# A change to a kernel

A Trainium2 kernel in Tile for eight cores. Each change is traced through the code before it is run; then its result is given, and at the end why.

## The inputs

From the reference program:

~~~python
kernel_name = 'mk_macaron_d1_jaxref_r8_d07b52'
~~~

The reference program's inputs, by name, type and shape, before any split over the cores:

~~~text
L0_attn_x: bfloat16 [4, 1024, 128]
L0_attn_w_qkv: bfloat16 [128, 384]
L0_attn_w_proj: bfloat16 [128, 128]
L0_ffn_router_w: bfloat16 [128, 14]
L0_ffn_rms_w: bfloat16 [14, 128]
L0_ffn_w1: bfloat16 [14, 128, 256]
L0_ffn_w2: bfloat16 [14, 256, 128]
L0_ffn_rms_w_s: bfloat16 [2, 128]
L0_ffn_w1_s: bfloat16 [2, 128, 256]
L0_ffn_w2_s: bfloat16 [2, 256, 128]
~~~

## The kernel

This version passes the check below.

~~~python
import math
import ml_dtypes
import numpy as np
import concourse.bass as bass
from concourse import mybir
from concourse.libnrt import PhysicalAddress, get_dma_mask_from_physical, logical_to_physical_core_id
F32 = mybir.dt.float32
BF16 = mybir.dt.bfloat16
U32 = mybir.dt.uint32
ACT = mybir.ActivationFunctionType
ALU = mybir.AluOpType
AX = mybir.AxisListType
EPS = 1e-5
RMS_EPS = 1.1920929e-07
GATE_EPS = 1e-9
NODE = 128
CHIP = 8
H, DH = 16, 8
SCALE = DH ** -0.5
def input_shard_spec():
    return {"L0_attn_x": (("core_a", "core_b"), None, None)}
def _bf(a):
    return np.asarray(a, np.float32).astype(ml_dtypes.bfloat16)
def _split3(v):
    v = np.asarray(v, np.float64)
    hi = _bf(v).astype(np.float64)
    mid = _bf(v - hi).astype(np.float64)
    lo = _bf(v - hi - mid).astype(np.float64)
    return hi, mid, lo
def _tables():
    slopes = np.array([2.0 ** (-0.5 * (i + 1)) for i in range(H)]) / SCALE
    hi, mid, lo = _split3(slopes)
    kc = np.zeros((2, 128, 8, 2, 64), np.float32)
    qc = np.zeros((2, 128, 512), np.float32)
    mk = np.zeros((2, 128, 64), np.float32)
    sc = np.zeros((128, 8), np.float32)
    u = np.arange(512)
    for par in range(2):
        tok_own = 2 * u + par
        tok_peer = 2 * u + 1 - par
        for r in range(4):
            for s, tok in enumerate((tok_own, tok_peer)):
                t2 = tok.reshape(8, 64)
                for j in range(3):
                    kc[par, 32 * r + 8 + j, :, s, :] = 8 * (t2 // 8)
                    kc[par, 32 * r + 11 + j, :, s, :] = t2 % 8
            for j in range(2):
                qc[par, 32 * r + 14 + j] = 128 * (u // 64) + 64
        w = np.arange(64)
        ktok = np.concatenate([2 * w + par, 2 * w + 1 - par])
        qtok = 2 * w + par
        mk[par] = (ktok[:, None] <= qtok[None, :])
    for g in range(4):
        for r in range(4):
            h = 4 * g + r
            for j in range(2):
                sc[32 * r + 8 + 3 * j, g] = hi[h]
                sc[32 * r + 9 + 3 * j, g] = mid[h]
                sc[32 * r + 10 + 3 * j, g] = lo[h]
                sc[32 * r + 14 + j, 4 + g] = -(hi, mid)[j][h]
    sel = np.zeros((128, 128), np.float32)
    for r in range(4):
        sel[32 * r + 8, 32 * r:32 * r + 32] = 1.0
    return kc.reshape(2, 128, 1024), qc, mk, sc, sel
def kernel(tc, ins, outs):
    nc = tc.nc
    x_in = ins["L0_attn_x"]
    out = outs[0]
    kc_np, qc_np, mk_np, sc_np, sel_np = _tables()
    kc_d = nc.inline_tensor(_bf(kc_np), name="kc_tab")
    qc_d = nc.inline_tensor(_bf(qc_np), name="qc_tab")
    mk_d = nc.inline_tensor(_bf(mk_np), name="mk_tab")
    sc_d = nc.inline_tensor(sc_np, name="sc_tab")
    sel_d = nc.inline_tensor(_bf(sel_np), name="sel_tab")
    idf_d = nc.inline_tensor(np.eye(128, dtype=np.float32), name="idf_tab")
    idb_d = nc.inline_tensor(_bf(np.eye(128)), name="idb_tab")
    misc_np = np.zeros((128, 24), np.float32)
    misc_np[:, 0:14] = np.arange(14)[None, :]
    misc_np[:, 16:18] = -0.5
    misc_np[:, 18:20] = -0.5
    misc_d = nc.inline_tensor(misc_np, name="misc_tab")
    gd = [nc.dram_tensor("gates_dram%d" % s, [14, 256], BF16) for s in range(2)]
    par = nc.sync.partition_id() % 2
    with (
        tc.sbuf_pool(name="const", bufs=1) as cp,
        tc.sbuf_pool(name="big", bufs=1) as bp,
        tc.sbuf_pool(name="work", bufs=2) as wp,
        tc.sbuf_pool(name="abuf", bufs=4) as ap_,
        tc.psum_pool(name="pz", bufs=2) as pz,
        tc.psum_pool(name="pacc", bufs=2) as pacc,
        tc.psum_pool(name="pm", bufs=2) as pm,
    ):
        xt = bp.tile([128, 4, 128], BF16, name="xt")
        xv = x_in[0].rearrange("(t p two) d -> two p t d", two=2, p=128)
        nc.sync.dma_start(xt[:], xv[bass.ds(par, 1)].squeeze(0))
        idf = cp.tile([128, 128], F32, name="idf")
        nc.scalar.dma_start(idf[:], idf_d[:])
        misc = cp.tile([128, 24], F32, name="misc")
        nc.scalar.dma_start(misc[:], misc_d[:])
        rw_b = cp.tile([128, 14], BF16, name="rw_b")
        nc.scalar.dma_start(rw_b[:], ins["L0_ffn_router_w"][:])
        rms_b = cp.tile([16, 128], BF16, name="rms_b")
        nc.sync.dma_start(rms_b[0:2, :], ins["L0_ffn_rms_w_s"][:])
        nc.sync.dma_start(rms_b[2:16, :], ins["L0_ffn_rms_w"][:])
        idb = cp.tile([128, 128], BF16, name="idb")
        nc.sync.dma_start(idb[:], idb_d[:])
        w1 = bp.tile([128, 16, 256], BF16, name="w1")
        w2 = bp.tile([128, 16, 2, 128], BF16, name="w2")
        nc.sync.dma_start(w1[:, 0:2], ins["L0_ffn_w1_s"][:].rearrange("e d f -> d e f"))
        nc.sync.dma_start(w2[:, 0:2], ins["L0_ffn_w2_s"][:].rearrange("e (p c) d -> p e c d", c=2))
        for a, b in ((0, 4), (4, 10), (10, 14)):
            nc.sync.dma_start(w1[:, 2 + a:2 + b], ins["L0_ffn_w1"][a:b].rearrange("e d f -> d e f"))
            nc.sync.dma_start(w2[:, 2 + a:2 + b], ins["L0_ffn_w2"][a:b].rearrange("e (p c) d -> p e c d", c=2))
        wqkv = bp.tile([128, 3, 4, 4, 8], BF16, name="wqkv")
        nc.sync.dma_start(wqkv[:], ins["L0_attn_w_qkv"][:].rearrange("d (t g r k) -> d t g r k", t=3, g=4, r=4))
        wpj = bp.tile([128, 4, 128], BF16, name="wpj")
        nc.gpsimd.memset(wpj[:], 0.0)
        wpv = ins["L0_attn_w_proj"][:].rearrange("(g r k) n -> r k g n", g=4, r=4)
        for r in range(4):
            nc.scalar.dma_start(wpj[32 * r:32 * r + 8], wpv[r])
        kc = bp.tile([128, 2, 512], BF16, name="kc")
        nc.sync.dma_start(kc[:], kc_d[:].rearrange("two p (s n) -> two p s n", s=2)[bass.ds(par, 1)].squeeze(0))
        qc = bp.tile([128, 512], BF16, name="qc")
        nc.sync.dma_start(qc[:], qc_d[:][bass.ds(par, 1)].squeeze(0))
        mk = cp.tile([128, 64], BF16, name="mk")
        nc.sync.dma_start(mk[:], mk_d[:][bass.ds(par, 1)].squeeze(0))
        sc = cp.tile([128, 8], F32, name="sc")
        nc.scalar.dma_start(sc[:], sc_d[:])
        sel = cp.tile([128, 128], BF16, name="sel")
        nc.scalar.dma_start(sel[:], sel_d[:])
        rw32 = cp.tile([128, 14], F32, name="rw32")
        nc.vector.tensor_copy(rw32[:], rw_b[:])
        rmp = pm.tile([128, 16], BF16, name="rmp", tag="m")
        nc.tensor.transpose(rmp[:], rms_b[:], idb[0:16, 0:16])
        rmsT = cp.tile([128, 16], F32, name="rmsT")
        nc.vector.tensor_copy(rmsT[:], rmp[:])
        w1s = bp.tile([128, 16, 256], BF16, name="w1s")
        for e in range(16):
            if e < 4:
                nc.vector.tensor_scalar(w1s[:, e], w1[:, e], rmsT[:, e:e + 1], None, ALU.mult)
            else:
                nc.gpsimd.tensor_scalar(w1s[:, e], w1[:, e], rmsT[:, e:e + 1], None, ALU.mult)
        wqa = bp.tile([128, 2, 4, 4, 32], BF16, name="wqa")
        nc.gpsimd.memset(wqa[:], 0.0)
        for t in range(2):
            nc.gpsimd.tensor_copy(wqa[:, t, :, :, 0:8], wqkv[:, t])
        vaug = bp.tile([128, 8, 16, 32], BF16, name="vaug")
        nc.gpsimd.memset(vaug[:], 1.0)
        hall = bp.tile([128, 2, 4, 2, 64], BF16, name="hall")
        hown = bp.tile([128, 2, 256], BF16, name="hown")
        hpeer = bp.tile([128, 2, 256], BF16, name="hpeer")
        kaug = [bp.tile([128, 2, 512], BF16, name="kaug%d" % g) for g in range(4)]
        qaug = [bp.tile([128, 512], BF16, name="qaug%d" % g) for g in range(4)]
        x1 = bp.tile([128, 4, 128], F32, name="x1")
        x2 = bp.tile([128, 4, 128], F32, name="x2")
        obuf = bp.tile([128, 4, 4, 2, 128], BF16, name="obuf")
        nc.vector.memset(obuf[:], 0.0)
        def ln_stats(src, s):
            mv = wp.tile([128, 2, 2], F32, name="mv")
            for t in range(2):
                st = wp.tile([128, 6], F32, name="st%d" % t)
                nc.vector.bn_stats(st[:], src[:, 2 * s + t])
                nc.vector.bn_aggr(mv[:, t], st[:])
            return mv
        def ffn_norm(src, s):
            mv = ln_stats(src, s)
            ab = wp.tile([128, 2, 2], F32, name="ab")
            nc.vector.tensor_scalar(ab[:, 0], mv[:, :, 1], EPS, None, ALU.add)
            nc.vector.tensor_scalar(ab[:, 1], mv[:, :, 1], 1.0 + RMS_EPS, RMS_EPS * EPS, ALU.mult, ALU.add)
            pw = wp.tile([128, 2, 2], F32, name="pw")
            nc.gpsimd.tensor_tensor(pw[:], ab[:], misc[:, 16:20].rearrange("p (a b) -> p a b", a=2), ALU.pow)
            xs = wp.tile([128, 2, 128], F32, name="xs")
            for t in range(2):
                nc.vector.tensor_scalar(xs[:, t], src[:, 2 * s + t], mv[:, t, 0:1], pw[:, 1, t:t + 1], ALU.subtract, ALU.mult)
            ir = wp.tile([128, 2], F32, name="ir")
            nc.vector.tensor_tensor(ir[:], pw[:, 0], ab[:, 1], ALU.mult)
            nc.vector.tensor_tensor(ir[:], ir[:], pw[:, 1], ALU.mult)
            tp = pm.tile([128, 2, 128], F32, name="tp", tag="m")
            for t in range(2):
                nc.tensor.transpose(tp[:, t], xs[:, t], idf[:])
            h16 = wp.tile([128, 256], BF16, name="h16")
            nc.vector.tensor_copy(h16[:], tp[:])
            h32 = wp.tile([128, 256], F32, name="h32")
            nc.scalar.copy(h32[:], tp[:])
            return h16, h32, ir
        def gates(h32, ir, s):
            lp = pm.tile([128, 2, 14], F32, name="lp", tag="m")
            for t in range(2):
                nc.tensor.matmul(lp[:, t], h32[:, 128 * t:128 * t + 128], rw32[:], start=True, stop=True)
            lg = wp.tile([128, 2, 14], F32, name="lg")
            nc.vector.tensor_tensor(lg[:], lp[:], ir[:].unsqueeze(2).to_broadcast([128, 2, 14]), ALU.mult)
            m8 = wp.tile([128, 2, 8], F32, name="m8")
            i8 = wp.tile([128, 2, 8], U32, name="i8")
            for t in range(2):
                nc.vector.max(m8[:, t], lg[:, t])
                nc.vector.max_index(i8[:, t], m8[:, t], lg[:, t])
            idx = wp.tile([128, 2, 2], F32, name="idx")
            nc.vector.tensor_copy(idx[:], i8[:, :, 0:2])
            ee = wp.tile([128, 2, 2, 14], F32, name="ee")
            d = wp.tile([128, 2, 14], F32, name="d")
            nc.vector.tensor_tensor(d[:], lg[:], m8[:, :, 0:1].to_broadcast([128, 2, 14]), ALU.subtract)
            th = wp.tile([128, 2, 14], F32, name="th")
            nc.scalar.activation(th[:], d[:], ACT.Tanh, scale=0.5)
            nc.vector.tensor_scalar(th[:], th[:], -1.0, 1.0, ALU.mult, ALU.add)
            rc = wp.tile([128, 2, 14], F32, name="rc")
            nc.vector.reciprocal(rc[:], th[:])
            nc.vector.tensor_scalar(ee[:, 0], rc[:], 2.0, -1.0, ALU.mult, ALU.add)
            io = misc[:, 0:14].unsqueeze(1).to_broadcast([128, 2, 14])
            o1 = wp.tile([128, 2, 14], F32, name="o1")
            o2 = wp.tile([128, 2, 14], F32, name="o2")
            nc.vector.tensor_tensor(o1[:], io, idx[:, :, 0:1].to_broadcast([128, 2, 14]), ALU.is_equal)
            nc.vector.tensor_tensor(o2[:], io, idx[:, :, 1:2].to_broadcast([128, 2, 14]), ALU.is_equal)
            nc.vector.tensor_tensor(o1[:], o1[:], o2[:], ALU.add)
            nc.vector.tensor_tensor(ee[:, 1], ee[:, 0], o1[:], ALU.mult)
            sm = wp.tile([128, 2, 2], F32, name="sm")
            nc.vector.tensor_reduce(sm[:], ee[:], AX.X, ALU.add)
            dn = wp.tile([128, 2], F32, name="dn")
            nc.vector.scalar_tensor_tensor(dn[:], sm[:, 0], GATE_EPS, sm[:, 1], ALU.mult, ALU.add)
            nc.vector.reciprocal(dn[:], dn[:])
            gt = wp.tile([128, 2, 14], F32, name="gt")
            nc.vector.tensor_tensor(gt[:], ee[:, 1], dn[:].unsqueeze(2).to_broadcast([128, 2, 14]), ALU.mult)
            gp = pm.tile([14, 2, 128], F32, name="gp", tag="m")
            for t in range(2):
                nc.tensor.transpose(gp[:, t], gt[:, t], idf[:])
            gT = wp.tile([14, 256], BF16, name="gT")
            nc.vector.tensor_copy(gT[:], gp[:])
            nc.sync.dma_start(gd[s][:], gT[:])
            G = wp.tile([128, 14, 256], BF16, name="G")
            nc.sync.dma_start(G[:, 0:6], gd[s][0:6].partition_broadcast(128))
            nc.sync.dma_start(G[:, 6:14], gd[s][6:14].partition_broadcast(128))
            return G
        def ffn(src, s, emit):
            h16, h32, ir = ffn_norm(src, s)
            G = gates(h32, ir, s)
            y = pacc.tile([128, 2, 128], F32, name="y", tag="acc")
            for k in range(8):
                z = pz.tile([128, 2, 2, 256], F32, name="z", tag="z")
                for e in range(2):
                    for c in range(2):
                        nc.tensor.matmul(z[:, e, c], w1s[:, 2 * k + e, c::2], h16[:], start=True, stop=True)
                a = ap_.tile([128, 2, 2, 256], BF16, name="a")
                nc.scalar.activation(a[:], z[:], ACT.Silu)
                if k:
                    a2 = ap_.tile([128, 2, 2, 256], BF16, name="a2")
                    gv = G[:, 2 * k - 2:2 * k].unsqueeze(2).to_broadcast([128, 2, 2, 256])
                    nc.vector.tensor_tensor(a2[:], a[:], gv, ALU.mult)
                    a = a2
                for t in range(2):
                    for e in range(2):
                        for c in range(2):
                            nc.tensor.matmul(
                                y[:, t], a[:, e, c, 128 * t:128 * t + 128], w2[:, 2 * k + e, c],
                                start=(k == 0 and t == 0 and e == 0 and c == 0), stop=(k == 7 and e == 1 and c == 1),
                                skip_group_check=True,
                            )
            emit(y)
        def attn_h(s):
            mv = ln_stats(x1, s)
            va = wp.tile([128, 2], F32, name="va")
            nc.vector.tensor_scalar(va[:], mv[:, :, 1], EPS, None, ALU.add)
            rs = wp.tile([128, 2], F32, name="rs")
            nc.gpsimd.tensor_tensor(rs[:], va[:], misc[:, 16:18], ALU.pow)
            hn = wp.tile([128, 2, 128], BF16, name="hn")
            for t in range(2):
                nc.vector.tensor_scalar(hn[:, t], x1[:, 2 * s + t], mv[:, t, 0:1], rs[:, t:t + 1], ALU.subtract, ALU.mult)
            tp = pm.tile([128, 256], BF16, name="tpb", tag="m")
            for t in range(2):
                nc.tensor.transpose(tp[:, 128 * t:128 * t + 128], hn[:, t], idb[:])
            nc.vector.tensor_copy(hown[:, s], tp[:])
            nc.gpsimd.tensor_copy(hall[:, s, :, 0], hown[:, s].rearrange("p (a n) -> p a n", a=4))
        def phys(logical):
            return logical_to_physical_core_id(logical, 0, trn_type="TRN2")
        def engines(src, dst, n, skip=0):
            free = get_dma_mask_from_physical(src, dst)
            got = [e for e in range(16) if free >> e & 1][skip:skip + n]
            assert len(got) == n, (src, dst, free)
            return sum(1 << e for e in got)
        def send_peer(cc, s):
            for arm in tc.SwitchCoreId([mybir.EngineType.Pool], n=NODE):
                me = arm.pa.phys
                base = arm.logical - arm.logical % CHIP
                peer = phys(base + ((arm.logical % CHIP) ^ 1))
                pa = PhysicalAddress.from_phys(peer)
                cc.remote_dma(
                    hpeer[:, s], hown[:, s], remote_sem=cc.sems[s], pid=pa.pnc, routing_id=pa.rid,
                    dma_engine_mask=engines(me, peer, 8),
                )
            cc.wait_inc(cc.sems[s], 8, acquire=[hpeer[:, s]])
        def send_root(cc, s, fin):
            for arm in tc.SwitchCoreId([mybir.EngineType.Pool], n=NODE):
                me = arm.pa.phys
                rank = arm.logical % CHIP
                root = phys(arm.logical - rank)
                pa = PhysicalAddress.from_phys(root)
                for t in range(2):
                    cc.remote_dma(
                        obuf[:, 2 * s + t, rank // 2, rank % 2], fin[:, t], remote_sem=cc.sems[2 + s], pid=pa.pnc, routing_id=pa.rid,
                        dma_engine_mask=engines(me, root, 4, 4 * t),
                    )
                if rank == 0:
                    cc.wait_inc(cc.sems[2 + s], 64, acquire=[obuf[:, 2 * s:2 * s + 2]])
        def qkv(s):
            nc.vector.tensor_copy(hall[:, s, :, 1], hpeer[:, s].rearrange("p (a n) -> p a n", a=4))
            for g in range(4):
                qp = pm.tile([128, 256], F32, name="qp", tag="m")
                nc.tensor.matmul(qp[:], wqa[:, 0, g].rearrange("d r k -> d (r k)"), hown[:, s], start=True, stop=True)
                nc.vector.scalar_tensor_tensor(qaug[g][:, 256 * s:256 * s + 256], qp[:], sc[:, g:g + 1], qc[:, 256 * s:256 * s + 256], ALU.add, ALU.add)
                kp = pm.tile([128, 512], F32, name="kp", tag="m")
                nc.tensor.matmul(kp[:], wqa[:, 1, g].rearrange("d r k -> d (r k)"), hall[:, s].rearrange("d a b n -> d (a b n)"), start=True, stop=True)
                nc.vector.scalar_tensor_tensor(kaug[g][:, s], kp[:], sc[:, 4 + g:5 + g], kc[:, s], ALU.add, ALU.add)
            vp = pm.tile([128, 4, 128], F32, name="vp", tag="m")
            for b in range(4):
                nc.tensor.matmul(vp[:, b], hall[:, s, b].rearrange("d a n -> d (a n)"), wqkv[:, 2].rearrange("d g r k -> d (g r k)"), start=True, stop=True)
            for b in range(4):
                nc.vector.tensor_copy(vaug[:, 4 * s + b, :, 0:8], vp[:, b].rearrange("p (h k) -> p h k", k=8))
        UNITS = (
            [[(0, 0, 256), (1, 64, 192), (3, 192, 64)], [(2, 128, 128)]],
            [[(0, 0, 256), (1, 0, 256)], [(2, 0, 256), (3, 0, 256)], [(4, 0, 256), (5, 64, 192), (7, 192, 64)], [(6, 128, 128)]],
        )
        def attn(s):
            oT = []
            for g in range(4):
                acc = pacc.tile([128, 256], F32, name="acc", tag="acc")
                nparts = sum(len(u) for u in UNITS[s])
                for rp in range(2):
                    cnt = 0
                    for unit in UNITS[s]:
                        S = pz.tile([128, 2, 512], F32, name="S", tag="z")
                        n = sum(w for _, _, w in unit)
                        for rr in range(2):
                            r = 2 * rp + rr
                            o = 0
                            for kb, q0, w in unit:
                                ks = kaug[g][32 * r:32 * r + 16, kb // 4, 128 * (kb % 4):128 * (kb % 4) + 128]
                                nc.tensor.matmul(
                                    S[:, rr, o:o + w], ks, qaug[g][32 * r:32 * r + 16, 256 * s + q0:256 * s + q0 + w],
                                    start=True, stop=True, tile_position=(32 * r, 0),
                                )
                                o += w
                        P = ap_.tile([128, 2, 512], BF16, name="P")
                        nc.scalar.activation(P[:, :, 0:n], S[:, :, 0:n], ACT.Exp, scale=SCALE)
                        o = 0
                        for kb, q0, w in unit:
                            if 256 * s + q0 == 64 * kb:
                                mb = mk[:].unsqueeze(1).to_broadcast([128, 2, 64])
                                nc.vector.tensor_tensor(P[:, :, o:o + 64], P[:, :, o:o + 64], mb, ALU.mult)
                            o += w
                        o = 0
                        for kb, q0, w in unit:
                            for rr in range(2):
                                r = 2 * rp + rr
                                nc.tensor.matmul(
                                    acc[32 * r:32 * r + 32, q0:q0 + w], vaug[:, kb, 4 * g + r], P[:, rr, o:o + w],
                                    start=(cnt == 0), stop=(cnt == nparts - 1), tile_position=(0, 32 * r), skip_group_check=True,
                                )
                            cnt += 1
                            o += w
                ab = wp.tile([128, 256], BF16, name="accs")
                nc.vector.tensor_copy(ab[:], acc[:])
                R = pm.tile([128, 256], F32, name="R", tag="m")
                nc.tensor.matmul(R[:], sel[:], ab[:], start=True, stop=True)
                rec = wp.tile([128, 256], F32, name="rec")
                nc.vector.reciprocal(rec[:], R[:])
                o_ = wp.tile([128, 256], BF16, name="oT%d" % g)
                nc.vector.tensor_tensor(o_[:], ab[:], rec[:], ALU.mult)
                oT.append(o_)
            for t in range(2):
                pp = pm.tile([128, 128], F32, name="pp", tag="m")
                for g in range(4):
                    nc.tensor.matmul(pp[:], oT[g][:, 128 * t:128 * t + 128], wpj[:, g], start=(g == 0), stop=(g == 3))
                nc.vector.tensor_tensor(x2[:, 2 * s + t], pp[:], x1[:, 2 * s + t], ALU.add)
        with tc.collective(
            replica_groups=[list(range(8))], shared_outs=[hpeer[:], obuf[:]], sems=4,
        ) as cc:
            for s in range(2):
                def emit1(y, s=s):
                    nc.vector.scalar_tensor_tensor(x1[:, 2 * s:2 * s + 2], y[:], 0.5, xt[:, 2 * s:2 * s + 2], ALU.mult, ALU.add)
                ffn(xt, s, emit1)
                attn_h(s)
                send_peer(cc, s)
            for s in range(2):
                qkv(s)
                attn(s)
            for s in range(2):
                fin = wp.tile([128, 2, 128], BF16, name="fin")
                def emit2(y, s=s, fin=fin):
                    nc.vector.scalar_tensor_tensor(fin[:], y[:], 0.5, x2[:, 2 * s:2 * s + 2], ALU.mult, ALU.add)
                ffn(x2, s, emit2)
                send_root(cc, s, fin)
        ov = out[:].rearrange("b (t p q) d -> p t b (q d)", t=4, q=2)
        for t in range(4):
            nc.sync.dma_start(ov[:, t], obuf[:, t].rearrange("p b q d -> p b (q d)"))
~~~

## The check

Each version is built for the chip and then run in the instruction-level simulator with its race detector on. The run must end, and the outputs must be finite and agree with the reference within bounds. A version can fail by a data race, a semaphore race, a deadlock, NaN or inf, wrong values, a read of memory that it has not written, or a refusal by the build. The simulator fills memory that was never written with NaN and refuses most reads of bytes that still belong to an earlier tile. Tile gives a tile its slot at its first write; tiles of one tag take their slots in the order in which the code first writes them, while other ready work may be reordered; a deadlock over slots is found when the kernel is built.

## Change 1, to the kernel above

~~~diff
--- before.py
+++ after.py
@@ -58,34 +58,31 @@
                 sc[32 * r + 9 + 3 * j, g] = mid[h]
                 sc[32 * r + 10 + 3 * j, g] = lo[h]
                 sc[32 * r + 14 + j, 4 + g] = -(hi, mid)[j][h]
-    sel = np.zeros((128, 128), np.float32)
-    for r in range(4):
-        sel[32 * r + 8, 32 * r:32 * r + 32] = 1.0
-    return kc.reshape(2, 128, 1024), qc, mk, sc, sel
+    return kc.reshape(2, 128, 1024), qc, mk, sc
 def kernel(tc, ins, outs):
     nc = tc.nc
     x_in = ins["L0_attn_x"]
     out = outs[0]
-    kc_np, qc_np, mk_np, sc_np, sel_np = _tables()
+    kc_np, qc_np, mk_np, sc_np = _tables()
     kc_d = nc.inline_tensor(_bf(kc_np), name="kc_tab")
     qc_d = nc.inline_tensor(_bf(qc_np), name="qc_tab")
     mk_d = nc.inline_tensor(_bf(mk_np), name="mk_tab")
     sc_d = nc.inline_tensor(sc_np, name="sc_tab")
-    sel_d = nc.inline_tensor(_bf(sel_np), name="sel_tab")
     idf_d = nc.inline_tensor(np.eye(128, dtype=np.float32), name="idf_tab")
     idb_d = nc.inline_tensor(_bf(np.eye(128)), name="idb_tab")
     misc_np = np.zeros((128, 24), np.float32)
     misc_np[:, 0:14] = np.arange(14)[None, :]
-    misc_np[:, 16:18] = -0.5
-    misc_np[:, 18:20] = -0.5
+    misc_np[:, 16:20] = -0.5
     misc_d = nc.inline_tensor(misc_np, name="misc_tab")
-    gd = [nc.dram_tensor("gates_dram%d" % s, [14, 256], BF16) for s in range(2)]
+    gd = [nc.dram_tensor("gates_dram%d" % s, [14, 256], BF16) for s in range(4)]
     par = nc.sync.partition_id() % 2
     with (
         tc.sbuf_pool(name="const", bufs=1) as cp,
         tc.sbuf_pool(name="big", bufs=1) as bp,
         tc.sbuf_pool(name="work", bufs=2) as wp,
-        tc.sbuf_pool(name="abuf", bufs=4) as ap_,
+        tc.sbuf_pool(name="abuf", bufs=12) as ap_,
+        tc.sbuf_pool(name="gbuf", bufs=4) as gp_,
+        tc.sbuf_pool(name="pbuf", bufs=6) as pp_,
         tc.psum_pool(name="pz", bufs=2) as pz,
         tc.psum_pool(name="pacc", bufs=2) as pacc,
         tc.psum_pool(name="pm", bufs=2) as pm,
@@ -93,31 +90,30 @@
         xt = bp.tile([128, 4, 128], BF16, name="xt")
         xv = x_in[0].rearrange("(t p two) d -> two p t d", two=2, p=128)
         nc.sync.dma_start(xt[:], xv[bass.ds(par, 1)].squeeze(0))
+        rms_b = cp.tile([16, 128], BF16, name="rms_b")
+        nc.scalar.dma_start(rms_b[0:2, :], ins["L0_ffn_rms_w_s"][:])
+        nc.scalar.dma_start(rms_b[2:16, :], ins["L0_ffn_rms_w"][:])
+        idb = cp.tile([128, 128], BF16, name="idb")
+        nc.scalar.dma_start(idb[:], idb_d[:])
+        w1 = bp.tile([128, 16, 256], BF16, name="w1")
+        w2 = bp.tile([128, 16, 2, 128], BF16, name="w2")
+        nc.scalar.dma_start(w1[:, 0:2], ins["L0_ffn_w1_s"][:].rearrange("e d f -> d e f"))
+        misc = cp.tile([128, 24], F32, name="misc")
+        nc.scalar.dma_start(misc[:], misc_d[:])
         idf = cp.tile([128, 128], F32, name="idf")
         nc.scalar.dma_start(idf[:], idf_d[:])
-        misc = cp.tile([128, 24], F32, name="misc")
-        nc.scalar.dma_start(misc[:], misc_d[:])
+        nc.sync.dma_start(w1[:, 2:6], ins["L0_ffn_w1"][0:4].rearrange("e d f -> d e f"))
         rw_b = cp.tile([128, 14], BF16, name="rw_b")
         nc.scalar.dma_start(rw_b[:], ins["L0_ffn_router_w"][:])
-        rms_b = cp.tile([16, 128], BF16, name="rms_b")
-        nc.sync.dma_start(rms_b[0:2, :], ins["L0_ffn_rms_w_s"][:])
-        nc.sync.dma_start(rms_b[2:16, :], ins["L0_ffn_rms_w"][:])
-        idb = cp.tile([128, 128], BF16, name="idb")
-        nc.sync.dma_start(idb[:], idb_d[:])
-        w1 = bp.tile([128, 16, 256], BF16, name="w1")
-        w2 = bp.tile([128, 16, 2, 128], BF16, name="w2")
-        nc.sync.dma_start(w1[:, 0:2], ins["L0_ffn_w1_s"][:].rearrange("e d f -> d e f"))
-        nc.sync.dma_start(w2[:, 0:2], ins["L0_ffn_w2_s"][:].rearrange("e (p c) d -> p e c d", c=2))
+        nc.scalar.dma_start(w2[:, 0:2], ins["L0_ffn_w2_s"][:].rearrange("e (p c) d -> p e c d", c=2))
+        for a, b in ((4, 10), (10, 14)):
+            nc.sync.dma_start(w1[:, 2 + a:2 + b], ins["L0_ffn_w1"][a:b].rearrange("e d f -> d e f"))
         for a, b in ((0, 4), (4, 10), (10, 14)):
-            nc.sync.dma_start(w1[:, 2 + a:2 + b], ins["L0_ffn_w1"][a:b].rearrange("e d f -> d e f"))
             nc.sync.dma_start(w2[:, 2 + a:2 + b], ins["L0_ffn_w2"][a:b].rearrange("e (p c) d -> p e c d", c=2))
         wqkv = bp.tile([128, 3, 4, 4, 8], BF16, name="wqkv")
         nc.sync.dma_start(wqkv[:], ins["L0_attn_w_qkv"][:].rearrange("d (t g r k) -> d t g r k", t=3, g=4, r=4))
-        wpj = bp.tile([128, 4, 128], BF16, name="wpj")
-        nc.gpsimd.memset(wpj[:], 0.0)
-        wpv = ins["L0_attn_w_proj"][:].rearrange("(g r k) n -> r k g n", g=4, r=4)
-        for r in range(4):
-            nc.scalar.dma_start(wpj[32 * r:32 * r + 8], wpv[r])
+        wpj = bp.tile([128, 128], BF16, name="wpj")
+        nc.sync.dma_start(wpj[:], ins["L0_attn_w_proj"][:])
         kc = bp.tile([128, 2, 512], BF16, name="kc")
         nc.sync.dma_start(kc[:], kc_d[:].rearrange("two p (s n) -> two p s n", s=2)[bass.ds(par, 1)].squeeze(0))
         qc = bp.tile([128, 512], BF16, name="qc")
@@ -125,28 +121,15 @@
         mk = cp.tile([128, 64], BF16, name="mk")
         nc.sync.dma_start(mk[:], mk_d[:][bass.ds(par, 1)].squeeze(0))
         sc = cp.tile([128, 8], F32, name="sc")
-        nc.scalar.dma_start(sc[:], sc_d[:])
-        sel = cp.tile([128, 128], BF16, name="sel")
-        nc.scalar.dma_start(sel[:], sel_d[:])
+        nc.sync.dma_start(sc[:], sc_d[:])
         rw32 = cp.tile([128, 14], F32, name="rw32")
-        nc.vector.tensor_copy(rw32[:], rw_b[:])
+        rmsT = cp.tile([128, 16], F32, name="rmsT")
         rmp = pm.tile([128, 16], BF16, name="rmp", tag="m")
         nc.tensor.transpose(rmp[:], rms_b[:], idb[0:16, 0:16])
-        rmsT = cp.tile([128, 16], F32, name="rmsT")
         nc.vector.tensor_copy(rmsT[:], rmp[:])
         w1s = bp.tile([128, 16, 256], BF16, name="w1s")
-        for e in range(16):
-            if e < 4:
-                nc.vector.tensor_scalar(w1s[:, e], w1[:, e], rmsT[:, e:e + 1], None, ALU.mult)
-            else:
-                nc.gpsimd.tensor_scalar(w1s[:, e], w1[:, e], rmsT[:, e:e + 1], None, ALU.mult)
         wqa = bp.tile([128, 2, 4, 4, 32], BF16, name="wqa")
-        nc.gpsimd.memset(wqa[:], 0.0)
-        for t in range(2):
-            nc.gpsimd.tensor_copy(wqa[:, t, :, :, 0:8], wqkv[:, t])
         vaug = bp.tile([128, 8, 16, 32], BF16, name="vaug")
-        nc.gpsimd.memset(vaug[:], 1.0)
-        hall = bp.tile([128, 2, 4, 2, 64], BF16, name="hall")
         hown = bp.tile([128, 2, 256], BF16, name="hown")
         hpeer = bp.tile([128, 2, 256], BF16, name="hpeer")
         kaug = [bp.tile([128, 2, 512], BF16, name="kaug%d" % g) for g in range(4)]
@@ -154,7 +137,13 @@
         x1 = bp.tile([128, 4, 128], F32, name="x1")
         x2 = bp.tile([128, 4, 128], F32, name="x2")
         obuf = bp.tile([128, 4, 4, 2, 128], BF16, name="obuf")
-        nc.vector.memset(obuf[:], 0.0)
+        neg = misc[:, 16:20].rearrange("p (a b) -> p a b", a=2)
+        def prep_w1(e):
+            eng = nc.scalar if e < 4 else (nc.gpsimd if e >= 9 else nc.vector)
+            if e < 4:
+                nc.scalar.activation(w1s[:, e], w1[:, e], ACT.Copy, scale=rmsT[:, e:e + 1])
+            else:
+                eng.tensor_scalar(w1s[:, e], w1[:, e], rmsT[:, e:e + 1], None, ALU.mult)
         def ln_stats(src, s):
             mv = wp.tile([128, 2, 2], F32, name="mv")
             for t in range(2):
@@ -165,25 +154,24 @@
         def ffn_norm(src, s):
             mv = ln_stats(src, s)
             ab = wp.tile([128, 2, 2], F32, name="ab")
+            nc.vector.tensor_scalar(ab[:, 1], mv[:, :, 1], 1.0 + RMS_EPS, RMS_EPS * EPS, ALU.mult, ALU.add)
             nc.vector.tensor_scalar(ab[:, 0], mv[:, :, 1], EPS, None, ALU.add)
-            nc.vector.tensor_scalar(ab[:, 1], mv[:, :, 1], 1.0 + RMS_EPS, RMS_EPS * EPS, ALU.mult, ALU.add)
             pw = wp.tile([128, 2, 2], F32, name="pw")
-            nc.gpsimd.tensor_tensor(pw[:], ab[:], misc[:, 16:20].rearrange("p (a b) -> p a b", a=2), ALU.pow)
+            nc.gpsimd.tensor_tensor(pw[:], ab[:], neg, ALU.pow)
             xs = wp.tile([128, 2, 128], F32, name="xs")
+            tp = pm.tile([128, 2, 128], F32, name="tp", tag="m")
             for t in range(2):
                 nc.vector.tensor_scalar(xs[:, t], src[:, 2 * s + t], mv[:, t, 0:1], pw[:, 1, t:t + 1], ALU.subtract, ALU.mult)
-            ir = wp.tile([128, 2], F32, name="ir")
-            nc.vector.tensor_tensor(ir[:], pw[:, 0], ab[:, 1], ALU.mult)
-            nc.vector.tensor_tensor(ir[:], ir[:], pw[:, 1], ALU.mult)
-            tp = pm.tile([128, 2, 128], F32, name="tp", tag="m")
-            for t in range(2):
                 nc.tensor.transpose(tp[:, t], xs[:, t], idf[:])
             h16 = wp.tile([128, 256], BF16, name="h16")
             nc.vector.tensor_copy(h16[:], tp[:])
             h32 = wp.tile([128, 256], F32, name="h32")
-            nc.scalar.copy(h32[:], tp[:])
+            nc.vector.tensor_copy(h32[:], tp[:])
+            ir = wp.tile([128, 2], F32, name="ir")
+            nc.vector.tensor_tensor(ir[:], pw[:, 0], ab[:, 1], ALU.mult)
+            nc.vector.tensor_tensor(ir[:], ir[:], pw[:, 1], ALU.mult)
             return h16, h32, ir
-        def gates(h32, ir, s):
+        def gates(h32, ir, dram):
             lp = pm.tile([128, 2, 14], F32, name="lp", tag="m")
             for t in range(2):
                 nc.tensor.matmul(lp[:, t], h32[:, 128 * t:128 * t + 128], rw32[:], start=True, stop=True)
@@ -193,24 +181,25 @@
             i8 = wp.tile([128, 2, 8], U32, name="i8")
             for t in range(2):
                 nc.vector.max(m8[:, t], lg[:, t])
-                nc.vector.max_index(i8[:, t], m8[:, t], lg[:, t])
-            idx = wp.tile([128, 2, 2], F32, name="idx")
-            nc.vector.tensor_copy(idx[:], i8[:, :, 0:2])
             ee = wp.tile([128, 2, 2, 14], F32, name="ee")
             d = wp.tile([128, 2, 14], F32, name="d")
             nc.vector.tensor_tensor(d[:], lg[:], m8[:, :, 0:1].to_broadcast([128, 2, 14]), ALU.subtract)
             th = wp.tile([128, 2, 14], F32, name="th")
             nc.scalar.activation(th[:], d[:], ACT.Tanh, scale=0.5)
-            nc.vector.tensor_scalar(th[:], th[:], -1.0, 1.0, ALU.mult, ALU.add)
-            rc = wp.tile([128, 2, 14], F32, name="rc")
-            nc.vector.reciprocal(rc[:], th[:])
-            nc.vector.tensor_scalar(ee[:, 0], rc[:], 2.0, -1.0, ALU.mult, ALU.add)
+            for t in range(2):
+                nc.vector.max_index(i8[:, t], m8[:, t], lg[:, t])
+            idx = wp.tile([128, 2, 2], F32, name="idx")
+            nc.vector.tensor_copy(idx[:], i8[:, :, 0:2])
             io = misc[:, 0:14].unsqueeze(1).to_broadcast([128, 2, 14])
             o1 = wp.tile([128, 2, 14], F32, name="o1")
             o2 = wp.tile([128, 2, 14], F32, name="o2")
             nc.vector.tensor_tensor(o1[:], io, idx[:, :, 0:1].to_broadcast([128, 2, 14]), ALU.is_equal)
             nc.vector.tensor_tensor(o2[:], io, idx[:, :, 1:2].to_broadcast([128, 2, 14]), ALU.is_equal)
             nc.vector.tensor_tensor(o1[:], o1[:], o2[:], ALU.add)
+            nc.vector.tensor_scalar(th[:], th[:], -1.0, 1.0, ALU.mult, ALU.add)
+            rc = wp.tile([128, 2, 14], F32, name="rc")
+            nc.vector.reciprocal(rc[:], th[:])
+            nc.vector.tensor_scalar(ee[:, 0], rc[:], 2.0, -1.0, ALU.mult, ALU.add)
             nc.vector.tensor_tensor(ee[:, 1], ee[:, 0], o1[:], ALU.mult)
             sm = wp.tile([128, 2, 2], F32, name="sm")
             nc.vector.tensor_reduce(sm[:], ee[:], AX.X, ALU.add)
@@ -224,36 +213,33 @@
                 nc.tensor.transpose(gp[:, t], gt[:, t], idf[:])
             gT = wp.tile([14, 256], BF16, name="gT")
             nc.vector.tensor_copy(gT[:], gp[:])
-            nc.sync.dma_start(gd[s][:], gT[:])
+            nc.sync.dma_start(dram[:], gT[:])
             G = wp.tile([128, 14, 256], BF16, name="G")
-            nc.sync.dma_start(G[:, 0:6], gd[s][0:6].partition_broadcast(128))
-            nc.sync.dma_start(G[:, 6:14], gd[s][6:14].partition_broadcast(128))
+            nc.sync.dma_start(G[:, 0:6], dram[0:6].partition_broadcast(128))
+            nc.sync.dma_start(G[:, 6:14], dram[6:14].partition_broadcast(128))
             return G
-        def ffn(src, s, emit):
-            h16, h32, ir = ffn_norm(src, s)
-            G = gates(h32, ir, s)
-            y = pacc.tile([128, 2, 128], F32, name="y", tag="acc")
-            for k in range(8):
-                z = pz.tile([128, 2, 2, 256], F32, name="z", tag="z")
+        def new_y():
+            return pacc.tile([128, 2, 128], F32, name="y", tag="acc")
+        def unit(k, h16, G, y):
+            z = pz.tile([128, 2, 2, 256], F32, name="z", tag="z")
+            for e in range(2):
+                for c in range(2):
+                    nc.tensor.matmul(z[:, e, c], w1s[:, 2 * k + e, c::2], h16[:], start=True, stop=True)
+            a = ap_.tile([128, 2, 2, 256], BF16, name="a")
+            nc.scalar.activation(a[:], z[:], ACT.Silu)
+            if k:
+                a2 = gp_.tile([128, 2, 2, 256], BF16, name="a2")
+                gv = G[:, 2 * k - 2:2 * k].unsqueeze(2).to_broadcast([128, 2, 2, 256])
+                nc.vector.tensor_tensor(a2[:], a[:], gv, ALU.mult)
+                a = a2
+            for t in range(2):
                 for e in range(2):
                     for c in range(2):
-                        nc.tensor.matmul(z[:, e, c], w1s[:, 2 * k + e, c::2], h16[:], start=True, stop=True)
-                a = ap_.tile([128, 2, 2, 256], BF16, name="a")
-                nc.scalar.activation(a[:], z[:], ACT.Silu)
-                if k:
-                    a2 = ap_.tile([128, 2, 2, 256], BF16, name="a2")
-                    gv = G[:, 2 * k - 2:2 * k].unsqueeze(2).to_broadcast([128, 2, 2, 256])
-                    nc.vector.tensor_tensor(a2[:], a[:], gv, ALU.mult)
-                    a = a2
-                for t in range(2):
-                    for e in range(2):
-                        for c in range(2):
-                            nc.tensor.matmul(
-                                y[:, t], a[:, e, c, 128 * t:128 * t + 128], w2[:, 2 * k + e, c],
-                                start=(k == 0 and t == 0 and e == 0 and c == 0), stop=(k == 7 and e == 1 and c == 1),
-                                skip_group_check=True,
-                            )
-            emit(y)
+                        nc.tensor.matmul(
+                            y[:, t], a[:, e, c, 128 * t:128 * t + 128], w2[:, 2 * k + e, c],
+                            start=(k == 0 and t == 0 and e == 0 and c == 0), stop=(k == 7 and e == 1 and c == 1),
+                            skip_group_check=True,
+                        )
         def attn_h(s):
             mv = ln_stats(x1, s)
             va = wp.tile([128, 2], F32, name="va")
@@ -261,13 +247,11 @@
             rs = wp.tile([128, 2], F32, name="rs")
             nc.gpsimd.tensor_tensor(rs[:], va[:], misc[:, 16:18], ALU.pow)
             hn = wp.tile([128, 2, 128], BF16, name="hn")
+            tp = pm.tile([128, 256], BF16, name="tpb", tag="m")
             for t in range(2):
                 nc.vector.tensor_scalar(hn[:, t], x1[:, 2 * s + t], mv[:, t, 0:1], rs[:, t:t + 1], ALU.subtract, ALU.mult)
-            tp = pm.tile([128, 256], BF16, name="tpb", tag="m")
-            for t in range(2):
                 nc.tensor.transpose(tp[:, 128 * t:128 * t + 128], hn[:, t], idb[:])
             nc.vector.tensor_copy(hown[:, s], tp[:])
-            nc.gpsimd.tensor_copy(hall[:, s, :, 0], hown[:, s].rearrange("p (a n) -> p a n", a=4))
         def phys(logical):
             return logical_to_physical_core_id(logical, 0, trn_type="TRN2")
         def engines(src, dst, n, skip=0):
@@ -300,93 +284,140 @@
                 if rank == 0:
                     cc.wait_inc(cc.sems[2 + s], 64, acquire=[obuf[:, 2 * s:2 * s + 2]])
         def qkv(s):
-            nc.vector.tensor_copy(hall[:, s, :, 1], hpeer[:, s].rearrange("p (a n) -> p a n", a=4))
+            ho = hown[:, s].rearrange("p (a n) -> p a n", a=4)
+            hp = hpeer[:, s].rearrange("p (a n) -> p a n", a=4)
             for g in range(4):
+                kp = pm.tile([128, 4, 2, 64], F32, name="kp", tag="m")
+                wk = wqa[:, 1, g].rearrange("d r k -> d (r k)")
+                nc.tensor.matmul(kp[:, :, 0], wk, ho, start=True, stop=True)
+                nc.tensor.matmul(kp[:, :, 1], wk, hp, start=True, stop=True)
+                nc.vector.scalar_tensor_tensor(kaug[g][:, s], kp[:].rearrange("p a b n -> p (a b n)"), sc[:, 4 + g:5 + g], kc[:, s], ALU.add, ALU.add)
                 qp = pm.tile([128, 256], F32, name="qp", tag="m")
                 nc.tensor.matmul(qp[:], wqa[:, 0, g].rearrange("d r k -> d (r k)"), hown[:, s], start=True, stop=True)
                 nc.vector.scalar_tensor_tensor(qaug[g][:, 256 * s:256 * s + 256], qp[:], sc[:, g:g + 1], qc[:, 256 * s:256 * s + 256], ALU.add, ALU.add)
-                kp = pm.tile([128, 512], F32, name="kp", tag="m")
-                nc.tensor.matmul(kp[:], wqa[:, 1, g].rearrange("d r k -> d (r k)"), hall[:, s].rearrange("d a b n -> d (a b n)"), start=True, stop=True)
-                nc.vector.scalar_tensor_tensor(kaug[g][:, s], kp[:], sc[:, 4 + g:5 + g], kc[:, s], ALU.add, ALU.add)
-            vp = pm.tile([128, 4, 128], F32, name="vp", tag="m")
-            for b in range(4):
-                nc.tensor.matmul(vp[:, b], hall[:, s, b].rearrange("d a n -> d (a n)"), wqkv[:, 2].rearrange("d g r k -> d (g r k)"), start=True, stop=True)
-            for b in range(4):
-                nc.vector.tensor_copy(vaug[:, 4 * s + b, :, 0:8], vp[:, b].rearrange("p (h k) -> p h k", k=8))
-        UNITS = (
-            [[(0, 0, 256), (1, 64, 192), (3, 192, 64)], [(2, 128, 128)]],
-            [[(0, 0, 256), (1, 0, 256)], [(2, 0, 256), (3, 0, 256)], [(4, 0, 256), (5, 64, 192), (7, 192, 64)], [(6, 128, 128)]],
-        )
-        def attn(s):
-            oT = []
-            for g in range(4):
-                acc = pacc.tile([128, 256], F32, name="acc", tag="acc")
-                nparts = sum(len(u) for u in UNITS[s])
+                if g == 0:
+                    wv = wqkv[:, 2].rearrange("d g r k -> d (g r k)")
+                    vp = pm.tile([128, 4, 16, 8], F32, name="vp", tag="m")
+                    for b in range(4):
+                        for i, hx in enumerate((ho, hp)):
+                            nc.tensor.matmul(vp[64 * i:64 * i + 64, b].rearrange("p h k -> p (h k)"), hx[:, b], wv, start=True, stop=True, tile_position=(0, 64 * i))
+                    nc.vector.tensor_copy(vaug[:, 4 * s:4 * s + 4, :, 0:8].rearrange("p b h k -> p (b h) k"), vp[:].rearrange("p b h k -> p (b h) k"))
+        def s_units(s, gs):
+            b = 4 * s
+            units = []
+            for g in gs:
                 for rp in range(2):
-                    cnt = 0
-                    for unit in UNITS[s]:
-                        S = pz.tile([128, 2, 512], F32, name="S", tag="z")
-                        n = sum(w for _, _, w in unit)
-                        for rr in range(2):
-                            r = 2 * rp + rr
-                            o = 0
-                            for kb, q0, w in unit:
-                                ks = kaug[g][32 * r:32 * r + 16, kb // 4, 128 * (kb % 4):128 * (kb % 4) + 128]
-                                nc.tensor.matmul(
-                                    S[:, rr, o:o + w], ks, qaug[g][32 * r:32 * r + 16, 256 * s + q0:256 * s + q0 + w],
-                                    start=True, stop=True, tile_position=(32 * r, 0),
-                                )
-                                o += w
-                        P = ap_.tile([128, 2, 512], BF16, name="P")
-                        nc.scalar.activation(P[:, :, 0:n], S[:, :, 0:n], ACT.Exp, scale=SCALE)
-                        o = 0
-                        for kb, q0, w in unit:
-                            if 256 * s + q0 == 64 * kb:
-                                mb = mk[:].unsqueeze(1).to_broadcast([128, 2, 64])
-                                nc.vector.tensor_tensor(P[:, :, o:o + 64], P[:, :, o:o + 64], mb, ALU.mult)
-                            o += w
-                        o = 0
-                        for kb, q0, w in unit:
-                            for rr in range(2):
-                                r = 2 * rp + rr
-                                nc.tensor.matmul(
-                                    acc[32 * r:32 * r + 32, q0:q0 + w], vaug[:, kb, 4 * g + r], P[:, rr, o:o + w],
-                                    start=(cnt == 0), stop=(cnt == nparts - 1), tile_position=(0, 32 * r), skip_group_check=True,
-                                )
-                            cnt += 1
-                            o += w
-                ab = wp.tile([128, 256], BF16, name="accs")
-                nc.vector.tensor_copy(ab[:], acc[:])
-                R = pm.tile([128, 256], F32, name="R", tag="m")
-                nc.tensor.matmul(R[:], sel[:], ab[:], start=True, stop=True)
-                rec = wp.tile([128, 256], F32, name="rec")
-                nc.vector.reciprocal(rec[:], R[:])
-                o_ = wp.tile([128, 256], BF16, name="oT%d" % g)
-                nc.vector.tensor_tensor(o_[:], ab[:], rec[:], ALU.mult)
-                oT.append(o_)
-            for t in range(2):
+                    if s:
+                        units.append((rp, 512, [(g, 0, 0, 256, 0), (g, 1, 0, 256, 256)], False))
+                        units.append((rp, 512, [(g, 2, 0, 256, 0), (g, 3, 0, 256, 256)], False))
+                    units.append((rp, 512, [
+                        (g, b, 0, 256, 192), (g, b + 3, 192, 64, 0), (g, b + 2, 128, 64, 64), (g, b + 1, 64, 64, 128),
+                        (g, b + 2, 192, 64, 448)], True))
+            for rp in range(2):
+                units.append((rp, 256, [(gs[0], b + 1, 128, 128, 0), (gs[1], b + 1, 128, 128, 128)], False))
+            return units
+        def attn_pair(s, gs):
+            acc = {g: pacc.tile([128, 256], F32, name="acc", tag="acc") for g in gs}
+            units = s_units(s, gs)
+            seen = set()
+            for ui, (rp, wid, pieces, masked) in enumerate(units):
+                S = pz.tile([128, 2, 512], F32, name="S", tag="z")
+                for g, kb, q0, w, o in pieces:
+                    for i in range(2):
+                        r = 2 * rp + i
+                        ks = kaug[g][32 * r:32 * r + 16, kb // 4, 128 * (kb % 4):128 * (kb % 4) + 128]
+                        nc.tensor.matmul(
+                            S[:, i, o:o + w], ks, qaug[g][32 * r:32 * r + 16, 256 * s + q0:256 * s + q0 + w],
+                            start=True, stop=True, tile_position=(32 * r, 0),
+                        )
+                P = pp_.tile([128, 2, 512], BF16, name="P")
+                nc.scalar.activation(P[:, :, 0:wid], S[:, :, 0:wid], ACT.Exp, scale=SCALE)
+                if masked:
+                    for i in range(2):
+                        v = P[:, i, 0:256].rearrange("p (a n) -> p a n", a=4)
+                        nc.vector.tensor_tensor(v, v, mk[:].unsqueeze(1).to_broadcast([128, 4, 64]), ALU.mult)
+                for g, kb, q0, w, o in pieces:
+                    for i in range(2):
+                        r = 2 * rp + i
+                        nc.tensor.matmul(
+                            acc[g][32 * r:32 * r + 32, q0:q0 + w], vaug[:, kb, 4 * g + r], P[:, i, o:o + w],
+                            start=(g, r) not in seen, stop=(ui >= len(units) - 2),
+                            tile_position=(0, 32 * r), skip_group_check=True,
+                        )
+                        seen.add((g, r))
+            out_ = []
+            for g in gs:
+                ab = wp.tile([128, 256], BF16, name="accs%d" % g)
+                nc.vector.tensor_copy(ab[:], acc[g][:])
+                out_.append(ab)
+            return out_
+        def attn_out(s, abs_):
+            for t in range(2):
+                tp = pm.tile([128, 16, 32], BF16, name="otp", tag="m")
+                for g in range(4):
+                    nc.tensor.transpose(tp[:, 4 * g:4 * g + 4].rearrange("p r k -> p (r k)"), abs_[g][:, 128 * t:128 * t + 128], idb[:])
+                rec = wp.tile([128, 16, 1], F32, name="rec")
+                nc.vector.reciprocal(rec[:], tp[:, :, 8:9])
+                o_ = wp.tile([128, 16, 8], BF16, name="o_")
+                nc.vector.tensor_tensor(o_[:], tp[:, :, 0:8], rec[:].to_broadcast([128, 16, 8]), ALU.mult)
+                tq = pm.tile([128, 128], BF16, name="tq", tag="m")
+                nc.tensor.transpose(tq[:], o_[:].rearrange("p h k -> p (h k)"), idb[:])
+                oT = wp.tile([128, 128], BF16, name="oT")
+                nc.vector.tensor_copy(oT[:], tq[:])
                 pp = pm.tile([128, 128], F32, name="pp", tag="m")
-                for g in range(4):
-                    nc.tensor.matmul(pp[:], oT[g][:, 128 * t:128 * t + 128], wpj[:, g], start=(g == 0), stop=(g == 3))
+                nc.tensor.matmul(pp[:], oT[:], wpj[:], start=True, stop=True)
                 nc.vector.tensor_tensor(x2[:, 2 * s + t], pp[:], x1[:, 2 * s + t], ALU.add)
+        nc.gpsimd.memset(obuf[:], 0.0)
+        ov = out[:].rearrange("b (t p q) d -> p t b (q d)", t=4, q=2)
         with tc.collective(
             replica_groups=[list(range(8))], shared_outs=[hpeer[:], obuf[:]], sems=4,
         ) as cc:
+            for e in range(4):
+                prep_w1(e)
+            pre = [ffn_norm(xt, 0)]
+            nc.vector.tensor_copy(rw32[:], rw_b[:])
+            pre.append(ffn_norm(xt, 1))
+            G = [gates(pre[0][1], pre[0][2], gd[0])]
+            for e in range(4, 16):
+                prep_w1(e)
+            nc.gpsimd.memset(wqa[:], 0.0)
+            for t in range(2):
+                nc.gpsimd.tensor_copy(wqa[:, t, :, :, 0:8], wqkv[:, t])
+            nc.gpsimd.memset(vaug[:], 1.0)
+            G.append(gates(pre[1][1], pre[1][2], gd[1]))
             for s in range(2):
-                def emit1(y, s=s):
-                    nc.vector.scalar_tensor_tensor(x1[:, 2 * s:2 * s + 2], y[:], 0.5, xt[:, 2 * s:2 * s + 2], ALU.mult, ALU.add)
-                ffn(xt, s, emit1)
-                attn_h(s)
-                send_peer(cc, s)
+                y = new_y()
+                for k in range(8):
+                    unit(k, pre[s][0], G[s], y)
+                nc.vector.scalar_tensor_tensor(x1[:, 2 * s:2 * s + 2], y[:], 0.5, xt[:, 2 * s:2 * s + 2], ALU.mult, ALU.add)
+                if s == 0:
+                    attn_h(0)
+            send_peer(cc, 0)
+            attn_h(1)
+            qkv(0)
+            send_peer(cc, 1)
+            with tc.manual_schedule(engines={mybir.EngineType.Activation}):
+                abs_ = attn_pair(0, (0, 1)) + attn_pair(0, (2, 3))
+                attn_out(0, abs_)
+                qkv(1)
+                abs_ = attn_pair(1, (0, 1))
+                p0 = ffn_norm(x2, 0)
+                g0 = gates(p0[1], p0[2], gd[2])
+                abs_ = abs_ + attn_pair(1, (2, 3))
+                attn_out(1, abs_)
+                y = new_y()
+                for k in range(8):
+                    if k == 6:
+                        p1 = ffn_norm(x2, 1)
+                    unit(k, p0[0], g0, y)
+                fin = [wp.tile([128, 2, 128], BF16, name="fin") for _ in range(2)]
+                nc.vector.scalar_tensor_tensor(fin[0][:], y[:], 0.5, x2[:, 0:2], ALU.mult, ALU.add)
+                g1 = gates(p1[1], p1[2], gd[3])
+                y = new_y()
+                for k in range(8):
+                    unit(k, p1[0], g1, y)
+                nc.vector.scalar_tensor_tensor(fin[1][:], y[:], 0.5, x2[:, 2:4], ALU.mult, ALU.add)
             for s in range(2):
-                qkv(s)
-                attn(s)
-            for s in range(2):
-                fin = wp.tile([128, 2, 128], BF16, name="fin")
-                def emit2(y, s=s, fin=fin):
-                    nc.vector.scalar_tensor_tensor(fin[:], y[:], 0.5, x2[:, 2 * s:2 * s + 2], ALU.mult, ALU.add)
-                ffn(x2, s, emit2)
-                send_root(cc, s, fin)
-        ov = out[:].rearrange("b (t p q) d -> p t b (q d)", t=4, q=2)
-        for t in range(4):
-            nc.sync.dma_start(ov[:, t], obuf[:, t].rearrange("p b q d -> p b (q d)"))
+                send_root(cc, s, fin[s])
+                for t in range(2 * s, 2 * s + 2):
+                    nc.sync.dma_start(ov[:, t], obuf[:, t].rearrange("p b q d -> p b (q d)"))
~~~

### Trace

1. Hunks in order.
- `_tables` loses `sel`. `misc` columns 16:20 are written in one line. `gd` grows to 4. `abuf` goes from 4 to 12, and there are new pools `gbuf` 4, `pbuf` 6.
- Loads move between the sync and scalar queues. `w1` arrives in slices 0:2, 2:6, 6:12, 12:16. `wpj` becomes `[128, 128]`.
- `hall` goes. The `w1s` scaling becomes `prep_w1` (ACT for e<4, VectorE 4..8, GpSimd 9..15).
- `ffn_norm`, `gates` and `attn_h` are reordered; `ffn` becomes `new_y` and `unit`.
- `qkv` feeds `hown` and `hpeer` straight to TensorE. `attn` becomes `s_units`, `attn_pair`, `attn_out`.
- The `obuf` memset moves to GpSimd. The main schedule is rewritten with `manual_schedule`, and output DMAs move inside the collective.

2. Names. Does anything still read `sel`, `hall`, `UNITS`, `emit` or `ffn`? `attn`, the old `qkv` and the `hall` copy in `attn_h` are all removed, and `ov` is defined before the collective. `unit` is called only as a function, and `s_units` uses `units`. The name `G` is a list outside, a parameter in `unit` and a local in `gates`. Nothing dangles.

3. Weights. `w1`: 0:2, then `[2:6]`, then `2+4:2+10`=6:12 and 12:16, all 16 slots. `w2`: 0:2, 2:6, 6:12, 12:16. `rw32` is copied before the first `gates`. `prep_w1(0..3)` uses `ACT.Copy` with `scale=rmsT[:, e:e + 1]`, a `[128,1]` fp32 SBUF operand; the Trainium skill's ScalarE page allows a scale as a per-partition pointer. No bias is passed. `rmsT` is written by the copy of `rmp` before it. e=4..15 follow in the second loop, before any `unit`. Every `w1s` slot has a writer.

4. PSUM space. `z` and `S` are 4096 bytes, two banks, times 2 = 4 banks; `pacc` 2; `pm` 2 with the largest tile `kp` at 4·2·64·4 = 2048 bytes. Eight banks, exactly the eight there are.
SBUF: the activation pools go from 3·4·2 KiB = 24 to 24+8+12 = 44 KiB, `big` is about 67 KiB, `work` about 30 KiB. The total is far under 208 KiB.

5. `qkv`. `kp[:, :, 0]` takes 4x64 columns with step 128, moving `ho` [128,4,64]; the second matmul writes `kp[:, :, 1]`. Does its `start=True` spoil the first half? On the PSUM page, the first flag clears bits and not data, and nothing accumulates afterwards, so both halves stand. Flattened (a, b, n) matches `kc` order [block, own/peer, 64].
`vp`: i=0 writes partitions 0:64, i=1 writes 64:128, with lhsT `hx[:, b]` [128,64] and column tile 0 or 64. The output start agrees with the tile position, and different column tiles may share a bank. Four b's cover 4·128 columns = 512 fp32. Own keys come first and peer keys second, as in `kc` and `mk`. The `vaug` merge of (b h) is legal: the b step 512 = 16·32. The `vaug` memset to 1.0 and the `wqa` fill precede in code and are tracked by Tile.

6. `s_units` for s=0, b=0. The masked unit has offsets 192:448 (kb 0, q 0:256), 0:64 (kb 3, q 192), 64:128 (kb 2, q 128), 128:192 (kb 1, q 64), 448:512 (kb 2, q 192). That is 512 columns without overlap. The mask covers 0:256, namely the diagonals of kb 3, 2, 1 and the first 64 columns of kb 0. All four are diagonal blocks. Missing so far: kb 1, q 128:256; the last two units supply it for both g's at offsets 0 and 128, `wid` 256. For s=1, kb 0..3 come whole in two units and b=4 repeats the pattern. Causal coverage is complete, with each pair once.

7. Accumulation. The first piece for each (g, r) is q 0:256 with `start` true, since `(g, r)` is absent from `seen`; for s=1 it is kb 0. It writes all 256 columns of its quadrant. Middle pieces add. The last pieces are in `units[-2]` (rp 0) and `units[-1]` (rp 1), where `stop` is true for all four r. `acc` tiles occupy separate banks and each r has its own quadrant, so no other group's start clears their bits.
Could row tiles collide in one bank of `S`? `S[:, i]` is a whole bank, and within one `S` it is written only by r = 2·rp+i. The slot's next tile waits for the exp that reads it. No two row tiles share a bank.

8. `attn_out`. `otp` column 4g+r, k comes from `abs_[g]` row 32r+k. k=8 is a ones column of `vaug`, so it is the denominator, the same bf16 row that `sel` used to pick. The transposes are bf16 to bf16 with even runs on 4-byte starts, the form the PSUM page calls right. `tensor_tensor` has one PSUM input; `rec` is in SBUF. `o_` flattens to h·8+k, which is the row order of raw `wpj`. K=128, M=128. Shapes and values agree.

9. Slots. `pacc` order: y0, y1, acc pair x4, y, y. Each pair is freed by its `accs` copies before the next pair begins, and the next y needs only that. `accs%d` has 2 slots, one per s. `h16`, `h32`, `ir`: pre0, pre1, p0, p1; pre1's are last read before p1 is made. `G`: four tiles, the third after the units of s=0. `fin`: two tiles, two slots.
`pm`: rmp, tp, tp, lp, gp and so on, each read out without needing a later `pm` tile; the `k == 6` norm uses one and releases it. ACT in code order: exps of pair (1,(0,1)), Tanh of g0 (needs `attn_out(0)`, earlier), exps of (2,3), Silus, then Tanh of g1 after the eighth Silu. Each waits only on earlier ACT work. No cycle is visible.

10. Cross-core traffic. `send_peer(0)` sends and then waits for 8, so both cores send before waiting. `attn_h(1)` uses GpSimd afterwards, dependent on nothing remote. `qkv(0)` reads `hpeer[:, 0]`, covered by `acquire=[hpeer[:, s]]`, while `send_peer(1)` targets `hpeer[:, 1]` under its own semaphore. The ranges are disjoint.

11. Output. Can the early DMA of `obuf[:, 0:2]` race? On the root, sem 2 must reach 8·2·4 = 64, and the acquire names exactly `obuf[:, 0:2]`; the s=1 arrivals go to `obuf[:, 2:4]` under sem 3. The other cores read their zeros. The memset on GpSimd is still coded before `tc.collective` with `obuf` in `shared_outs`. How entry signals readiness is not in the printed lines, but the memset precedes that entry as it did.

12. `gates`. `max_index` still follows `max`, and `ee[:, 0]` is written before its use with `o1`. `ir` is computed after the copies and returned whole. `gd[0..3]` gives each call its own DRAM buffer.

13. Weighing. No fault was met. The riskiest new access is the root's output DMA inside the collective, closed by `acquire=[obuf[:, 2 * s:2 * s + 2]]` with separate semaphores per s. Remaining doubt lies in how the builder takes `manual_schedule` and ACT Copy with a pointer scale. The forecast is a pass.

Verdict before the run: it passes the check (chance of passing: 77 in 100).

### Result

The version passed the check.

## Why change 1 passed

A near version failed with a data race:

~~~text
concourse.bass_interp.WorkerRaceCondition: Worker process crashed during simulation: 1 (exit code 1)
Worker 1 raised bass_rust.RaceCondition: Multi-core race on obuf_178: prior op issued by core 0, current op issued by core 2 (detected on core 0)
WRITE(obuf_178) without proper synchronization with prior op WRITE(obuf_178) which is core 0 Pool instruction #19, but this WRITE is only synchronized with core 0 Pool instructions through #4.
Prior Instruction I-297 :  PL Memset wait:S[DMAHOSTGEN0_88]>=16 out=[dt.bfloat16@obuf_178_set:[[4096, 128], [1, 4096]]] mode=Const constant=0  update:S[Pool_88]++1 layer=timed_kernel
[cut]
~~~

From that version to this one:

~~~diff
--- before.py
+++ after.py
@@ -368,4 +368,5 @@
                 nc.tensor.matmul(pp[:], oT[:], wpj[:], start=True, stop=True)
                 nc.vector.tensor_tensor(x2[:, 2 * s + t], pp[:], x1[:, 2 * s + t], ALU.add)
+        nc.gpsimd.memset(obuf[:], 0.0)
         ov = out[:].rearrange("b (t p q) d -> p t b (q d)", t=4, q=2)
         with tc.collective(
@@ -384,5 +385,4 @@
                 nc.gpsimd.tensor_copy(wqa[:, t, :, :, 0:8], wqkv[:, t])
             nc.gpsimd.memset(vaug[:], 1.0)
-            nc.gpsimd.memset(obuf[:], 0.0)
             G.append(gates(pre[1][1], pre[1][2], gd[1]))
             for s in range(2):
~~~

The easiest place to break is the root's `obuf`. Every core, through `send_root`, writes into core 0's copy by remote DMA, and core 0 also zero-fills it. No local dependency on core 0 reaches a write issued by another core, so the fill must be finished before the peers are told that the buffer is ready. In this version `nc.gpsimd.memset(obuf[:], 0.0)` stands before `with tc.collective(`, where `obuf[:]` is in `shared_outs`.

The near version had the same memset inside the block, after the `vaug` memset. Its message names the pair: core 0's Pool memset, instruction #19, covering all 4096 elements per partition, and a WRITE of `obuf_178` issued by core 2. That write was ordered after core 0's Pool instructions only through #4. So the readiness given at entry covered earlier Pool work and not the later fill. The rule is read from the message and from the one moved line. In the starting kernel `nc.vector.memset(obuf[:], 0.0)` likewise stood before the block.

The root's early output DMA is kept right by `acquire=[obuf[:, 2 * s:2 * s + 2]]` at 64 increments, 8 cores times 2 sends times 4.

On a chip. No chip run of this version is shown, and a pass in the simulator leaves that open.

The trace in hindsight. Step 11 came nearest: it saw that the memset "precedes that entry as it did", but left the entry's signal open as unprinted, and step 13 ranked the output DMA first. The near version's run settles that doubt for this kernel: the fill after entry races, the one before it passes.

Step 10 is false in "sends and then waits for 8, so both cores send before waiting". `cc.wait_inc` by default executes nothing and holds no engine; later accesses of `hpeer[:, s]` on this core wait for the 8. Its conclusion stands.

The pass also settles step 13's doubt about `manual_schedule` and the Copy with a pointer scale, as far as the check goes.

To carry over. When the local fill of a buffer that peers write remotely is moved, check that it still stands before the collective block that lists the buffer in `shared_outs`, since a fill inside the block was not covered by what the peers' writes waited for.
